# A change to a kernel

A Trainium2 kernel in raw Bass. Each change is traced through the code before it is run; then its result is given, and at the end why.

## The inputs

From the reference program:

~~~python
kernel_name = 'mk_perceiver_d2_seqx_r8_82b5a5'
~~~

The reference program's inputs, by name, type and shape:

~~~text
x: float32 [2, 128, 128]
ctx_1024: float32 [2, 2048, 128]
fside_BxSxS2_0: float32 [2, 128, 2048]
mask_1xSxS2_if1: int32 [1, 128, 2048]
mask_BxSxS2_ik1: int32 [2, 128, 2048]
L0_xattn_Wq: float32 [128, 128]
L0_xattn_bq: float32 [128]
L0_xattn_Wk: float32 [128, 128]
L0_xattn_bk: float32 [128]
L0_xattn_Wv: float32 [128, 128]
L0_xattn_bv: float32 [128]
L0_xattn_Wo: float32 [128, 128]
L0_xattn_bo: float32 [128]
L0_attn_W_write: float32 [128, 128]
L0_attn_W_read: float32 [128, 128]
L0_attn_decay: float32 []
L0_attn_log_alpha: float32 []
L0_ffn_w_gate: float32 [8, 128]
L0_ffn_w_fc: float32 [8, 64, 128]
L0_ffn_w_proj: float32 [8, 128, 64]
L1_xattn_wq_k: float32 [128, 128]
L1_xattn_wq_b: float32 [128]
L1_xattn_wk_k: float32 [128, 128]
L1_xattn_wk_b: float32 [128]
L1_xattn_wv_k: float32 [128, 128]
L1_xattn_wv_b: float32 [128]
L1_xattn_wo_k: float32 [128, 128]
L1_xattn_wo_b: float32 [128]
L1_attn_W_qkv: float32 [384, 128]
L1_attn_b_qkv: float32 [384]
L1_ffn_norm_g: float32 [128]
L1_ffn_norm_b: float32 [128]
L1_ffn_slot_g: float32 [128]
L1_ffn_slot_b: float32 [128]
L1_ffn_scale: float32 [1]
L1_ffn_slot_embeds: float32 [16, 64, 128]
L1_ffn_Wg: float32 [16, 128, 256]
L1_ffn_bg: float32 [16, 256]
L1_ffn_Wu: float32 [16, 128, 256]
L1_ffn_bu: float32 [16, 256]
L1_ffn_Wd: float32 [16, 256, 128]
L1_ffn_bd: float32 [16, 128]
~~~

## The kernel

This version passes the check below. Parts that the changes do not touch are left out, as marked.

~~~python
from contextlib import ExitStack
import concourse.bass as bass
from concourse import mybir
ALU = mybir.AluOpType
ACT = mybir.ActivationFunctionType
AX_X = mybir.AxisListType.X
F32 = mybir.dt.float32
BF16 = mybir.dt.bfloat16
I32 = mybir.dt.int32
B, N, D, T = 2, 128, 128, 2048
C = T // 128
HALF = T // 2
HEADS, DH = 16, 8
PARTS = 3
ROWS = PARTS * PARTS * DH
E0, I0 = 8, 64
E1, SLOTS, F1 = 16, 64, 256
# ... lines 18 to 22 left out
ITEMS = B * HEADS
# ... lines 24 to 30 stand in the diff
THIRD = (("wq1", 128), ("wo1", 128), ("wo1_b_rows", 128), ("wqkv_t", 384), ("bv_rows", 128), ("future", 128),
# ... lines 32 to 38 stand in the diff
mask1_ready s0_psum s0_masked s0_args s0_exp pt0_psum pt0_ready o0_psum o0_ready y0_psum x_ready
# ... lines 40 to 43 left out
scores_psum scores_masked exp_ready pt_psum pt_copied pg_dve pg_pool pv_psum heads_copied heads_psum
# ... lines 45 to 51 stand in the diff
    views, at = {}, 0
    for name, n in names:
        views[name] = packed[:, at:at + n]
        at += n
    return views
def build(nc, a, out, k_dram, q_dram):
    with ExitStack() as ctx:
        def sb(name, shape, dt=F32):
# ... lines 60 to 69 stand in the diff
        ctx_t = sb("ctx_t", [128, B, T])
# ... lines 71 to 73 left out
        k_parts = sb("k_parts", [128, PARTS, B, T], BF16)
        keys = sb("keys", [ROWS, RING, T], BF16)
        queries = sb("queries", [ROWS, HEADS, B * N], BF16)
        v = sb("v", [128, B, C, D])
        lg = sb("lg", [128, 2, T])
# ... lines 79 to 84 stand in the diff
        wg = ctx_t[:, :, :].rearrange("p b t -> p (b t)").rearrange("p (e f) -> p e f", e=E1)
# ... lines 86 to 91 left out
        xn = sb("xn", [128, B, D])
# ... lines 93 to 99 left out
        t0 = sb("t0", [128, B * N])
# ... lines 101 to 107 stand in the diff
        rowc = cols[:, 16:18]
        bqbk = cols[:, 18:19]
        alpha, lgam, e1col = cols[:, 19:20], cols[:, 20:21], cols[:, 21:22]
# ... lines 111 to 117 stand in the diff
        router = sb("router", [128, 8, B * E0])
        versus = sb("versus", [128, 3, B * E0 * E0])
        ps = ctx.enter_context(nc.psum_tensor("ps", [128, 8, 512], F32))
        def wide(slot):
            return ps[:, 2 * slot:2 * slot + 2, :].rearrange("p a n -> p (a n)")
        combine = lg[:, 0, :].rearrange("p (e b n) -> p e b n", e=E1, b=B)
        combine_t = lg[:, 1, :].rearrange("p (e n) -> p e n", e=E1)
        dispatch_t = pg[:, 0, :].rearrange("p (k n) -> p k n", k=16)
        dispatch = pg[:, 1, :].rearrange("p (b n) -> p b n", b=B)
        slots_t = mask1[:, 0, :].rearrange("p (e b n) -> p e b n", e=E1, b=B)
# ... lines 128 to 134 left out
        xt2 = xnt[:, :, 1:N + 1]
# ... lines 136 to 170 stand in the diff
            sp.dma_start(wu, a["wu"]).then_inc(s["wu_in"], 16)
            sp.dma_start(wd, a["wd"]).then_inc(s["wd_in"], 16)
            sp.dma_start(bd, a["bd"]).then_inc(s["bd_in"], 16)
            for i in range(RING, ITEMS):
                sp.wait_ge(s["scores_psum"], 2 * (i - RING) + 2)
                load_keys(i)
            sp.wait_ge(s["out_ready"], 2)
            sp.dma_start(out.rearrange("b n d -> n b d"), x[4]).then_inc(s["out_saved"], 16)
            sp.wait_ge(s["out_saved"], 16)
        @block.gpsimd
        def _(pool):
            chain = [0]
            def link(ins):
                chain[0] += 1
                ins.then_inc(s["pool_chain"], 1)
                pool.wait_ge(s["pool_chain"], chain[0])
            def inverse_root(k, n=B):
                pool.wait_ge(s["var_ready"], k + 1)
                pool.tensor_tensor(rstd[:, 0:n], ve[:, 0:n], minus_half[:, 0:n], ALU.pow).then_inc(s["rstd_ready"], 1)
# ... lines 190 to 193 left out
            def split(kb):
                b, half = kb // 2, kb % 2
                part = [k_parts[:, p, b, half * HALF:(half + 1) * HALF] for p in range(PARTS)]
                rest = k_full[:, kb % 2, :]
                pool.wait_ge(s["kp_copied"], kb + 1)
                link(pool.tensor_tensor(rest, rest, part[0], ALU.subtract))
# ... lines 200 to 215 stand in the diff
                    pool.wait_ge(s["pt_copied"], 2 * i + n + 1)
                    if n == 0 and i >= 2:
                        pool.wait_ge(s["pv_psum"], i - 1)
                    g = g_t[:, i // HEADS].rearrange("p c n -> p (c n)")[:, q * 512:(q + 1) * 512]
                    pool.tensor_tensor(pg[:, i % 2, q * 512:(q + 1) * 512], pc[:, n, :], g, ALU.mult)\
                        .then_inc(s["pg_pool"], 1)
# ... lines 222 to 224 left out
        def _(act):
            act.wait_ge(s["first_in"], 16)
            act.activation(e1col, w["decay"], ACT.Exp, scale=-1.0).then_inc(s["decay_exp"], 1)
            act.activation(alpha, w["log_alpha"], ACT.Exp).then_inc(s["decay_exp"], 1)
# ... lines 229 to 241 stand in the diff
                if kb >= 2:
                    act.wait_ge(s["k_parts"], kb - 1)
                act.activation(k_full[:, kb % 2, :], wide(kb % 2), ACT.Identity, bias=w["wk1_b"])
                act.activation(k_parts[:, 0, b, half * HALF:(half + 1) * HALF], wide(kb % 2), ACT.Identity,
                               bias=w["wk1_b"]).then_inc(s["kp_copied"], 1)
            act.wait_ge(s["logits_max"], 1)
            act.activation(router[:, 2, :], router[:, 1, :], ACT.Exp).then_inc(s["router_exp"], 1)
            act.wait_ge(s["h0_psum"], 1)
# ... lines 250 to 291 stand in the diff
                    act.wait_ge(s["hmid_ready"], 2 * (e - 1))
                for k in range(2):
                    act.activation(gate_h[:, e % 2, k, :], ps[:, 4 + e % 2, k * 128:(k + 1) * 128], ACT.Gelu,
                                   bias=w["bg"][:, 2 * e + k:2 * e + k + 1]).then_inc(s["gate_ready"], 1)
        @block.vector
        def _(dve):
            chain = [0]
            def link(ins):
                chain[0] += 1
                ins.then_inc(s["dve_chain"], 1)
                dve.wait_ge(s["dve_chain"], chain[0])
            norms = [0]
            def normalise(xin, xout, k, n=B):
                for b in range(n):
                    link(dve.bn_stats(stats[:, b, :], xin[:, b, :]))
                    link(dve.bn_aggr(mv[:, b, :], stats[:, b, :]))
                dve.tensor_scalar(ve[:, 0:n], mv[:, 0:n, 1:2].rearrange("p b o -> p (b o)"), EPS, None, ALU.add)\
                   .then_inc(s["var_ready"], 1)
                dve.wait_ge(s["rstd_ready"], k + 1)
                for b in range(n):
                    ins = dve.tensor_scalar(xout[:, b, :], xin[:, b, :], mv[:, b, 0:1], rstd[:, b:b + 1],
                                            ALU.subtract, ALU.mult)
                    if n == B:
                        ins.then_inc(s["xn_ready"], 1)
                    else:
                        ins.then_inc(s["se_ready"], 1)
# ... lines 318 to 327 stand in the diff
            keep_transpose(0)
            dve.wait_ge(s["decay_exp"], 1)
            dve.tensor_scalar(e1col, e1col, 1.0, None, ALU.add).then_inc(s["decay_one"], 1)
# ... lines 331 to 336 left out
            link(dve.tensor_tensor(xb[:, :, :], x[0], w["bo_rows"].unsqueeze(1).to_broadcast([128, B, D]), ALU.add))
# ... lines 338 to 355 left out
                dve.tensor_tensor(bias0[:, o], m0c[:, o], f, ALU.mult).then_inc(s["s0_args"], 1)
# ... lines 357 to 373 left out
            def keep_values(vb):
                b, half = vb // 2, vb % 2
                dve.wait_ge(s["vp_psum"], vb + 1)
                dve.tensor_tensor(v[:, b, half * 8:half * 8 + 8, :], wide(vb % 2).rearrange("p (c d) -> p c d", c=8),
                                  w["wv1_b_rows"].unsqueeze(1).to_broadcast([128, 8, D]), ALU.add)\
                   .then_inc(s["v_ready"], 1)
            dve.wait_ge(s["v0_psum"], 1)
            dve.tensor_copy(t0[:, :], ps[:, 7, 0:256]).then_inc(s["v0_ready"], 1)
# ... lines 382 to 403 stand in the diff
                return t.rearrange("p (b e) -> p b e", b=B)
# ... lines 405 to 409 left out
            dve.tensor_tensor(by_batch(shifted), by_batch(l), over_rest(top), ALU.subtract).then_inc(s["logits_max"], 1)
# ... lines 411 to 420 left out
            link(dve.scalar_tensor_tensor(out=wts, in0=rank, scalar=1.5, in1=ex, op0=ALU.is_lt, op1=ALU.mult))
# ... lines 422 to 438 stand in the diff
            link(dve.tensor_scalar(t0[:, :], ps[:, 5, 0:256], w["wq1_b"], -S1_SCALE, ALU.add, ALU.mult))
            link(dve.tensor_copy(q_split[:, 0, :], t0[:, :]))
# ... lines 441 to 446 stand in the diff
                   .then_inc(s["set_ready"], 1)
# ... lines 448 to 460 stand in the diff
            def by_group(i, n):
                q = 2 * n
                dve.wait_ge(s["pt_psum"], 4 * i + q + 1)
                if n == 0 and i >= 2:
                    dve.wait_ge(s["pv_psum"], i - 1)
# ... lines 466 to 482 stand in the diff
            dve.wait_ge(s["wo_psum"], 1)
# ... lines 484 to 488 left out
            dve.tensor_scalar(t0[:, :], ps[:, 7, 0:256], w["bq_self"], -S0_SCALE, ALU.add, ALU.mult).then_inc(s["q2_ready"], 1)
            dve.wait_ge(s["v2_psum"], 1)
            dve.tensor_tensor(t2[:, :].rearrange("p (b n) -> p b n", b=B), ps[:, 3, 0:256].rearrange("p (b n) -> p b n", b=B),
                              w["bv_rows"].unsqueeze(1).to_broadcast([128, B, D]), ALU.add).then_inc(s["v2_ready"], 1)
            dve.wait_ge(s["cs_psum"], 1)
            for b in range(B):
                dve.tensor_tensor_reduce(lg[:, 0, b * N:(b + 1) * N], ps[:, 4, b * N:(b + 1) * N], w["future"], 1.0, FAR,
                                         ALU.add, ALU.min, m2[:, b:b + 1]).then_inc(s["cs_masked"], 1)
# ... lines 497 to 505 left out
            dve.tensor_scalar(t0[:, :], ps[:, 6, 0:256], w["norm_g"], w["norm_b"], ALU.mult, ALU.add).then_inc(s["xft_ready"], 1)
# ... lines 507 to 532 stand in the diff
                    dve.wait_ge(s["y_psum"], e - 1)
                dve.tensor_tensor(eo[:, e % 2, :], ps[:, 2 + e % 2, 0:128], bd[:, e, :], ALU.add).then_inc(s["eo_ready"], 1)
            dve.wait_ge(s["bd_in"], 16)
# ... lines 536 to 552 left out
        def _(pe):
            mm, tp = pe.matmul, pe.transpose
# ... lines 555 to 585 left out
            def project_keys(kb):
                b, half = kb // 2, kb % 2
                if kb < 2:
                    pe.wait_ge(s["s0_masked"], 3 + kb)
                else:
                    pe.wait_ge(s["kp_copied"], kb - 1)
                for n in range(2):
                    ins = mm(ps[:, 2 * half + n, :], w["wk1"],
                             ctx_t[:, b, half * HALF + n * 512:half * HALF + (n + 1) * 512], start=True, stop=True)
                ins.then_inc(s["kp_psum"], 1)
            def project_values(vb):
                b, half = vb // 2, vb % 2
                if vb < 2:
                    pe.wait_ge(s["kp_copied"], 3 + vb)
                else:
                    pe.wait_ge(s["v_ready"], vb - 1)
                for c in range(8):
                    t = (half * 8 + c) * 128
                    ins = mm(ps[:, 2 * half + c // 4, (c % 4) * 128:(c % 4 + 1) * 128], ctx_t[:, b, t:t + 128], w["wv1"],
                             start=True, stop=True)
# ... lines 606 to 612 stand in the diff
                for q in range(4):
# ... lines 614 to 616 left out
                    for n in range(4):
# ... lines 618 to 625 stand in the diff
                    ins = mm(ps[:, 6, b * N:(b + 1) * N], ctx_r[:, b, c, :], pg[:, b, c * 128:(c + 1) * 128],
                             start=(c == 0), stop=(c == C - 1))
                ins.then_inc(s["o0_psum"], 1)
# ... lines 629 to 635 stand in the diff
                ins = mm(ps[:, 7, b * N:(b + 1) * N], xt(b), w["ww_t"], start=True, stop=True)
            ins.then_inc(s["v0_psum"], 1)
# ... lines 638 to 655 stand in the diff
                ins = mm(ps[:, 7, b * E0:(b + 1) * E0], xt(b), w["wgate_t"], start=True, stop=True)
            ins.then_inc(s["rl_psum"], 1)
# ... lines 658 to 664 stand in the diff
                    at = b * 512 + k * 128
# ... lines 666 to 673 left out
            transpose_rows(3, 6)
# ... lines 675 to 689 stand in the diff
                    at = half * HALF + n * 512
                    ins = mm(ps[:, 2 * half + n, :], queries[:, h, b * N:(b + 1) * N], keys[:, i % RING, at:at + 512],
# ... lines 692 to 747 stand in the diff
            ins.then_inc(s["att_psum"], 1)
# ... lines 749 to 754 left out
            mm(ps[:, 7, 0:256], w["wqkv_t"][:, 0:128], xt2, start=True, stop=True).then_inc(s["q2_psum"], 1)
            mm(ps[:, 5, 0:256], w["wqkv_t"][:, 128:256], xt2, start=True, stop=True).then_inc(s["k2_psum"], 1)
# ... lines 757 to 774 left out
            pe.wait_ge(s["xft_ready"], 1)
# ... lines 776 to 802 stand in the diff
                    pe.wait_ge(s["gate_ready"], 2 * (e - 1))
# ... lines 804 to 838 left out
def kernel(**inputs):
# ... lines 840 to 843 left out
    def rows(vector):
# ... lines 845 to 850 stand in the diff
    select = np.zeros((128, 4, DH), f)
# ... lines 852 to 855 left out
    qkv_b = i["L1_attn_b_qkv"]
    parts = {
# ... lines 858 to 865 left out
# ... lines 866 to 882 stand in the diff
# ... lines 883 to 892 left out
    for name, array in arrays.items():
# ... lines 894 to 900 stand in the diff
    return r.results[0]["out_0"]
~~~

## The check

Each version is built for the chip and then run in the instruction-level simulator with its race detector on. The run must end, and the outputs must be finite and agree with the reference within bounds. A version can fail by a data race, a semaphore race, a deadlock, NaN or inf, wrong values, a read of memory that it has not written, or a refusal by the build. The simulator fills memory that was never written with NaN and refuses most reads of bytes that still belong to an earlier tile.

## Change 1, to the kernel above

~~~diff
--- before.py
+++ after.py
@@ -24,7 +24,8 @@
 RING = 4
 S0_SCALE = float(D) ** -0.5
 S1_SCALE = float(DH) ** -0.5
-FIRST = (("ident", 128), ("x", B * D), ("wq_t", 128), ("wk_t", 128), ("wv_t", 128), ("wo", 128), ("bo_rows", 128),
+START = (("ident", 128), ("x", B * D))
+FIRST = (("wq_t", 128), ("wk_t", 128), ("wv_t", 128), ("wo", 128), ("bo_rows", 128),
          ("bq", 1), ("bk", 1), ("bv", 1), ("decay", 1), ("log_alpha", 1), ("wk1_b", 1))
 SECOND = (("wk1", 128), ("wv1", 128), ("wv1_b_rows", 128), ("steps", 128), ("causal", 128), ("ww_t", 128), ("wr_t", 128),
           ("wgate_t", E0), ("lower", E0 * E0), ("wfc_t", E0 * I0), ("wproj_t", E0 * I0))
@@ -32,7 +33,7 @@
          ("select", 4 * DH), ("norm_g_rows", 128), ("norm_b_rows", 128), ("bg", 2 * E1), ("bu", 2 * E1),
          ("wq1_b", 1), ("bq_self", 1), ("bk_self", 1), ("norm_g", 1), ("norm_b", 1), ("slot_g", 1), ("slot_b", 1), ("scale", 1))
 SIGNALS = """
-first_in second_in third_in ctxt_in0 ctxt_in1 ctxr_in mask0_in mask1_in g_in slots_in wg_in wu_in wd_in bd_in
+start_in first_in second_in third_in ctxt_in0 ctxt_in1 ctxr_in mask0_in mask1_in g_in slots_in wg_in wu_in wd_in bd_in
 ones_set dve_chain pool_chain
 var_ready rstd_ready xn_ready xnt_psum xnt_ready
 fold_src fold_psum fold_ready qp_psum qp_ready row_psum xb_ready
@@ -45,7 +46,7 @@
 at_ready att_psum att_ready wo_psum
 q2_psum k2_psum v2_psum q2_ready k2_ready v2_ready cs_psum cs_masked cs_exp pst_psum pst_ready ys_psum
 se_rstd se_ready se_psum set_ready xf_ready xft_ready
-ln_psum ln_max combine_exp ls_psum ls_shift dispatch_exp dispatch_ready dt_psum dt_dve dt_act ct_psum ct_dve ct_act
+ln_psum ln_max combine_exp ls_psum ls_max dispatch_exp dispatch_ready dt_psum dt_dve ct_psum ct_dve ct_act
 sl_psum sl_dve sl_act g_psum u_psum gate_ready hmid_ready eo_psum eo_ready y_psum out_ready out_saved
 """.split()
 def columns(packed, names):
@@ -60,10 +61,11 @@
             return ctx.enter_context(nc.sbuf_tensor(name, shape, dt))
         s = {name: ctx.enter_context(nc.semaphore(name)) for name in SIGNALS}
         keys_in = [s[f"keys_in{i}"] for i in range(RING)]
+        start = sb("start", [128, sum(n for _, n in START)])
         first = sb("first", [128, sum(n for _, n in FIRST)])
-        second = sb("second", [128, sum(n for _, n in SECOND)])
+        second = sb("second", [128, T])
         third = sb("third", [128, sum(n for _, n in THIRD)])
-        w = {**columns(first, FIRST), **columns(second, SECOND), **columns(third, THIRD)}
+        w = {**columns(start, START), **columns(first, FIRST), **columns(second, SECOND), **columns(third, THIRD)}
         ident = w["ident"]
         ones = sb("ones", [128, 128])
         minus_half = sb("minus_half", [128, 8])
@@ -79,6 +81,7 @@
         pg = sb("pg", [128, 2, T])
         pc = sb("pc", [128, 2, 512])
         se_t = sb("se_t", [128, NS])
+        ring = [lg[:, 0, :], lg[:, 1, :], second[:, :]]
         mask0 = g_t[:, 1].rearrange("p c n -> p (c n)")
         k_full = g_t[:, 0].rearrange("p (u c) n -> p u (c n)", u=2)
         se = pc[:, :, :].rearrange("p a (k d) -> p (a k) d", d=D)
@@ -101,7 +104,7 @@
         t1 = sb("t1", [128, B * N])
         t2 = sb("t2", [128, B * N])
         q_split = sb("q_split", [128, PARTS, B * N], BF16)
-        heads_sb = sb("heads_sb", [128, 512])
+        heads_sb = sb("heads_sb", [128, 256])
         cols = sb("cols", [128, 96])
         m0 = cols[:, 0:4]
         flag, nflag, bias0, m0c, den0, rinv0 = (cols[:, 4 + 2 * i:6 + 2 * i] for i in range(6))
@@ -111,7 +114,7 @@
         m2, den2, rinv2 = cols[:, 22:24], cols[:, 24:26], cols[:, 26:28]
         m_c, den_c, rinv_c = cols[:, 28:30], cols[:, 30:32], cols[:, 32:34]
         sg, sbias = cols[:, 34:35], cols[:, 35:36]
-        mn = cols[:, 36:40]
+        mn = cols[:, 72:78]
         d_max, d_sum = cols[:, 40:56], cols[:, 56:72]
         den1 = sb("den1", [128, ITEMS])
         rinv1 = sb("rinv1", [128, ITEMS])
@@ -136,35 +139,36 @@
         block = ctx.enter_context(nc.Block())
         @block.sync
         def _(sp):
+            sp.dma_start(start[:, :], a["start"]).then_inc(s["start_in"], 16)
             sp.dma_start(first[:, :], a["first"]).then_inc(s["first_in"], 16)
             sp.dma_start(ctx_t[:, 0, :], a["ctx_t"][:, 0, :]).then_inc(s["ctxt_in0"], 16)
             sp.dma_start(mask0.bitcast(I32), a["mask0"]).then_inc(s["mask0_in"], 16)
             sp.dma_start(ctx_t[:, 1, :], a["ctx_t"][:, 1, :]).then_inc(s["ctxt_in1"], 16)
-            sp.dma_start(second[:, :], a["second"]).then_inc(s["second_in"], 16)
+            sp.dma_start(second[:, 0:sum(n for _, n in SECOND)], a["second"]).then_inc(s["second_in"], 16)
             sp.dma_start(ctx_r[:, :, :, :], a["ctx_r"]).then_inc(s["ctxr_in"], 16)
             sp.dma_start(se, a["slots"]).then_inc(s["slots_in"], 16)
             sp.dma_start(third[:, :], a["third"]).then_inc(s["third_in"], 16)
             sp.dma_start(mask1[:, :, :].bitcast(I32), a["mask1"]).then_inc(s["mask1_in"], 16)
             for b in range(B):
                 sp.wait_ge(s["k_parts"], 2 * b + 2)
-                sp.dma_start(k_dram[b].rearrange("a r t -> r a t"), k_parts[:, :, b, :]).then_inc(s["k_saved"], 16)
+                for p in range(PARTS):
+                    sp.dma_start(k_dram[b, :, p], k_parts[:, p, b, :]).then_inc(s["k_saved"], 16)
             sp.wait_ge(s["s0_masked"], 4)
             sp.dma_start(g_t[:, :, :, :], a["g_t"]).then_inc(s["g_in"], 16)
             def load_keys(i):
                 b, h = i // HEADS, i % HEADS
-                for r in range(PARTS):
-                    sp.dma_start(keys[24 * r:24 * r + 24, i % RING, :], k_dram[b, :, DH * h:DH * h + DH, :])\
-                      .then_inc(keys_in[i % RING], 16)
-            sp.wait_ge(s["k_saved"], 32)
+                sp.dma_start(keys[:, i % RING, :], k_dram[b, h].rearrange("p d t -> (p d) t").unsqueeze(0)
+                             .to_broadcast([PARTS, PARTS * DH, T])).then_inc(keys_in[i % RING], 16)
+            sp.wait_ge(s["k_saved"], 16 * B * PARTS)
             for i in range(RING):
                 load_keys(i)
             sp.wait_ge(s["q_parts"], 1)
-            sp.dma_start(q_dram.rearrange("a r n -> r a n"), q_split[:, :, :]).then_inc(s["q_saved"], 16)
+            sp.dma_start(q_dram.rearrange("r p n -> p r n"), q_split[:, :, :]).then_inc(s["q_saved"], 16)
             sp.wait_ge(s["q_saved"], 16)
             for r in range(PARTS):
-                for p in range(PARTS):
-                    sp.dma_start(queries[24 * r + 8 * p:24 * r + 8 * p + 8, :, :],
-                                 q_dram[r].rearrange("(h d) n -> d h n", d=DH)).then_inc(s["queries_in"], 16)
+                sp.dma_start(queries[24 * r:24 * r + 24, :, :],
+                             q_dram[r].rearrange("(d h) n -> d (h n)", d=DH).unsqueeze(0)
+                             .to_broadcast([PARTS, DH, HEADS * B * N])).then_inc(s["queries_in"], 16)
             sp.wait_ge(s["vp_psum"], 4)
             sp.dma_start(wg, a["wg"]).then_inc(s["wg_in"], 16)
             sp.wait_ge(s["o0_psum"], 2)
@@ -200,16 +204,16 @@
                 link(pool.tensor_scalar(part[1], rest, 1.0, 0.0, ALU.mult, ALU.add))
                 pool.tensor_tensor(part[2], rest, part[1], ALU.subtract).then_inc(s["k_parts"], 1)
             split(0)
+            inverse_root(1)
             split(1)
-            inverse_root(1)
+            inverse_root(2)
             split(2)
-            inverse_root(2, 8)
-            split(3)
-            inverse_root(3)
-            inverse_root(4)
             pool.wait_ge(s["mask1_in"], 16)
             pool.tensor_scalar(mask1[:, :, :], mask1[:, :, :].bitcast(I32), -MASKED, MASKED, ALU.mult, ALU.add)\
                 .then_inc(s["mask1_ready"], 1)
+            inverse_root(3)
+            split(3)
+            inverse_root(4, 8)
             pool.wait_ge(s["g_in"], 16)
             for i in range(ITEMS):
                 for n, q in enumerate((1, 3)):
@@ -229,13 +233,13 @@
             act.wait_ge(s["decay_one"], 1)
             act.activation(lgam, e1col, ACT.Ln).then_inc(s["decay_log"], 1)
             act.wait_ge(s["decay_log"], 1)
+            for b in range(B):
+                act.wait_ge(s["s0_args"], b + 1)
+                act.activation(lg[:, b, :], lg[:, b, :], ACT.Exp, bias=bias0[:, b:b + 1], scale=nflag[:, b:b + 1],
+                               accum_out=den0[:, b:b + 1]).then_inc(s["s0_exp"], 1)
             act.wait_ge(s["second_in"], 16)
             act.wait_ge(s["decay_one"], 2)
             act.activation(w["steps"], w["steps"], ACT.Exp, scale=lgam).then_inc(s["decay_log"], 1)
-            for b in range(B):
-                act.wait_ge(s["s0_args"], b + 1)
-                act.activation(lg[:, b, :], lg[:, b, :], ACT.Exp, bias=bias0[:, b:b + 1], scale=nflag[:, b:b + 1],
-                               accum_out=den0[:, b:b + 1]).then_inc(s["s0_exp"], 1)
             for kb in range(4):
                 b, half = kb // 2, kb % 2
                 act.wait_ge(s["kp_psum"], kb + 1)
@@ -250,42 +254,48 @@
             act.activation(hid, ps[:, 4:6, :].rearrange("p a n -> p (a n)"), ACT.Gelu).then_inc(s["gelu0_ready"], 1)
             def exponentials(i):
                 act.wait_ge(s["scores_masked"], 2 * i + 2)
-                act.activation(lg[:, i % 2, :], lg[:, i % 2, :], ACT.Exp, bias=mn[:, 2 * (i % 2) + 1:2 * (i % 2) + 2],
+                act.activation(ring[i % 3], ring[i % 3], ACT.Exp, bias=mn[:, 2 * (i % 3) + 1:2 * (i % 3) + 2],
                                scale=-1.0, accum_out=den1[:, i:i + 1]).then_inc(s["exp_ready"], 1)
+            def copy_quarter(i, n):
+                act.wait_ge(s["pt_psum"], 4 * i + 2 * n + 2)
+                if i > 0:
+                    act.wait_ge(s["pg_pool"], 2 * (i - 1) + n + 1)
+                act.activation(pc[:, n, :], ps[:, 7 if n else 5, :], ACT.Copy).then_inc(s["pt_copied"], 1)
+            def copy_heads(g):
+                act.wait_ge(s["pv_psum"], 2 * g + 2)
+                if g:
+                    act.wait_ge(s["heads_psum"], g)
+                act.activation(heads_sb[:, :], ps[:, 6, 0:256], ACT.Copy).then_inc(s["heads_copied"], 1)
             exponentials(0)
             for i in range(ITEMS):
-                for n in range(2):
-                    act.wait_ge(s["pt_psum"], 4 * i + 2 * n + 2)
-                    if i > 0:
-                        act.wait_ge(s["pg_pool"], 2 * (i - 1) + n + 1)
-                    act.activation(pc[:, n, :], ps[:, 5, :], ACT.Copy).then_inc(s["pt_copied"], 1)
                 if i + 1 < ITEMS:
                     exponentials(i + 1)
-                if i % 4 == 0 and i:
-                    act.wait_ge(s["pv_psum"], i)
-                    act.activation(heads_sb[:, :], ps[:, 6, :], ACT.Copy).then_inc(s["heads_copied"], 1)
-            act.wait_ge(s["pv_psum"], ITEMS)
-            act.wait_ge(s["heads_psum"], ITEMS // 4 - 1)
-            act.activation(heads_sb[:, :], ps[:, 6, :], ACT.Copy).then_inc(s["heads_copied"], 1)
+                copy_quarter(i, 0)
+                if i % 2 and i >= 3:
+                    copy_heads((i - 3) // 2)
+                copy_quarter(i, 1)
+            copy_heads(ITEMS // 2 - 1)
             act.wait_ge(s["k2_psum"], 1)
             act.activation(t1[:, :], ps[:, 5, 0:256], ACT.Identity, bias=w["bk_self"]).then_inc(s["k2_ready"], 1)
             for b in range(B):
                 act.wait_ge(s["cs_masked"], b + 1)
                 act.activation(lg[:, 0, b * N:(b + 1) * N], lg[:, 0, b * N:(b + 1) * N], ACT.Exp, bias=m2[:, b:b + 1],
                                scale=-1.0, accum_out=den2[:, b:b + 1]).then_inc(s["cs_exp"], 1)
+            for g in range(4):
+                act.wait_ge(s["ls_max"], g + 1)
+                for t in range(4 * g, 4 * g + 4):
+                    ins = act.activation(dispatch_t[:, t, :], ps[:, 4 + g, (t % 4) * N:(t % 4 + 1) * N], ACT.Exp,
+                                         bias=d_max[:, t:t + 1], accum_out=d_sum[:, t:t + 1])
+                ins.then_inc(s["dispatch_exp"], 1)
             for b in range(B):
                 act.wait_ge(s["ln_max"], b + 1)
-                act.activation(combine[:, :, b, :], wide(b).rearrange("p (e n) -> p e n", e=E1), ACT.Exp, bias=m_c[:, b:b + 1],
-                               accum_out=den_c[:, b:b + 1]).then_inc(s["combine_exp"], 1)
-            act.wait_ge(s["ls_shift"], 1)
-            act.activation(pg[:, 0, :], pg[:, 0, :], ACT.Exp).then_inc(s["dispatch_exp"], 1)
-            act.wait_ge(s["ct_psum"], 1)
-            act.activation(lg[:, 1, 1024:2048], wide(3), ACT.Copy).then_inc(s["ct_act"], 1)
-            act.wait_ge(s["dt_psum"], 1)
-            act.activation(dispatch[:, 1, :], wide(1), ACT.Copy).then_inc(s["dt_act"], 1)
+                act.activation(combine[:, :, b, :], wide(b).rearrange("p (e n) -> p e n", e=E1), ACT.Exp,
+                               bias=m_c[:, b:b + 1], accum_out=den_c[:, b:b + 1]).then_inc(s["combine_exp"], 1)
             act.wait_ge(s["sl_psum"], 2)
             act.activation(slots_t[:, :, 1, :], wide(1).rearrange("p (e n) -> p e n", e=E1), ACT.Copy)\
                .then_inc(s["sl_act"], 1)
+            act.wait_ge(s["ct_psum"], 2)
+            act.activation(lg[:, 1, 1024:2048], wide(3), ACT.Copy).then_inc(s["ct_act"], 1)
             for e in range(E1):
                 act.wait_ge(s["g_psum"], e + 1)
                 if e >= 2:
@@ -318,10 +328,11 @@
             def keep_transpose(k):
                 dve.wait_ge(s["xnt_psum"], k + 1)
                 dve.tensor_copy(xt2, ps[:, 6, 0:256].rearrange("p (b n) -> p b n", b=B)).then_inc(s["xnt_ready"], 1)
+            dve.wait_ge(s["start_in"], 16)
+            normalise(x[0], xn, 0)
             dve.wait_ge(s["first_in"], 16)
             dve.tensor_tensor(t2[:, 0:1], w["bq"], w["bk"], ALU.mult).then_inc(s["fold_src"], 1)
             dve.tensor_scalar(wob[:, :], w["wo"], w["bv"], None, ALU.mult).then_inc(s["fold_src"], 1)
-            normalise(x[0], xn, 0)
             dve.wait_ge(s["fold_psum"], 1)
             dve.tensor_copy(folds[:, 0:387], ps[:, 7, 0:387]).then_inc(s["fold_ready"], 1)
             dve.wait_ge(s["ones_set"], 2)
@@ -382,22 +393,15 @@
             dve.wait_ge(s["st_psum"], 1)
             dve.tensor_tensor(t1[:, :].rearrange("p (b n) -> p b n", b=B), ps[:, 4, 0:256].rearrange("p (b n) -> p b n", b=B),
                               w["steps"].unsqueeze(1).to_broadcast([128, B, N]), ALU.mult).then_inc(s["sm_ready"], 1)
-            keep_values(0)
             dve.wait_ge(s["rd_psum"], 1)
             dve.tensor_copy(t2[:, :], ps[:, 5, 0:256]).then_inc(s["rd_ready"], 1)
-            keep_values(1)
             dve.wait_ge(s["ro_psum"], 1)
             link(dve.scalar_tensor_tensor(out=xb[:, :, :].rearrange("p b d -> p (b d)"), in0=ps[:, 6, 0:256], scalar=alpha,
                                           in1=xn[:, :, :].rearrange("p b d -> p (b d)"), op0=ALU.mult, op1=ALU.add))
             link(dve.tensor_tensor(x[2][:, :, :], x[1][:, :, :], xb[:, :, :], ALU.add))
-            dve.wait_ge(s["slots_in"], 16)
-            dve.wait_ge(s["third_in"], 16)
-            normalise(se, se, 2, 8)
-            link(dve.tensor_tensor(sg, w["slot_g"], w["scale"], ALU.mult))
-            link(dve.tensor_tensor(sbias, w["slot_b"], w["scale"], ALU.mult))
-            normalise(x[2], xn, 3)
+            normalise(x[2], xn, 2)
             keep_transpose(2)
-            keep_values(2)
+            keep_values(0)
             l, shifted, ex, rank, wts, gates = (router[:, i, :] for i in (0, 1, 2, 3, 4, 5))
             pair, top = router[:, 6, 0:B], router[:, 7, 0:B]
             def by_batch(t):
@@ -422,17 +426,19 @@
             link(dve.tensor_reduce(pair, by_batch(wts), AX_X, ALU.add))
             link(dve.reciprocal(pair, pair))
             link(dve.tensor_tensor(by_batch(gates), by_batch(wts), over_rest(pair), ALU.mult))
+            keep_values(1)
             dve.wait_ge(s["gelu0_ready"], 1)
             dve.tensor_tensor(hid.rearrange("p (g i) -> p g i", i=I0), hid.rearrange("p (g i) -> p g i", i=I0),
                               gates.unsqueeze(2).to_broadcast([128, B * E0, I0]), ALU.mult).then_inc(s["hw_ready"], 1)
-            keep_values(3)
+            keep_values(2)
             for b in range(B):
                 dve.wait_ge(s["ht_psum"], b + 1)
                 dve.tensor_copy(lg[:, 1, b * 512:(b + 1) * 512], ps[:, 6 + b, :]).then_inc(s["ht_ready"], 1)
             dve.wait_ge(s["f0_psum"], 1)
             link(dve.tensor_tensor(x[3][:, :, :].rearrange("p b d -> p (b d)"), ps[:, 4, 0:256],
                                    x[2][:, :, :].rearrange("p b d -> p (b d)"), ALU.add))
-            normalise(x[3], xn, 4)
+            dve.wait_ge(s["third_in"], 16)
+            normalise(x[3], xn, 3)
             keep_transpose(3)
             link(dve.tensor_tensor(xb[:, :, :], x[3][:, :, :], w["wo1_b_rows"].unsqueeze(1).to_broadcast([128, B, D]), ALU.add))
             dve.wait_ge(s["q1_psum"], 1)
@@ -441,6 +447,11 @@
             link(dve.tensor_tensor(t0[:, :], t0[:, :], q_split[:, 0, :], ALU.subtract))
             link(dve.tensor_copy(q_split[:, 1, :], t0[:, :]))
             dve.tensor_tensor(q_split[:, 2, :], t0[:, :], q_split[:, 1, :], ALU.subtract).then_inc(s["q_parts"], 1)
+            keep_values(3)
+            dve.wait_ge(s["slots_in"], 16)
+            normalise(se, se, 4, 8)
+            link(dve.tensor_tensor(sg, w["slot_g"], w["scale"], ALU.mult))
+            link(dve.tensor_tensor(sbias, w["slot_b"], w["scale"], ALU.mult))
             for n in range(2):
                 dve.wait_ge(s["se_psum"], n + 1)
                 dve.tensor_scalar(se_t[:, n * 512:(n + 1) * 512], ps[:, 6 + n, :], sg, sbias, ALU.mult, ALU.add)\
@@ -448,13 +459,13 @@
             dve.wait_ge(s["mask1_ready"], 1)
             dve.wait_ge(s["g_in"], 16)
             def mask_scores(i, half):
-                b, slot = i // HEADS, 2 * (i % 2) + half
+                b, slot = i // HEADS, 2 * (i % 3) + half
                 dve.wait_ge(s["scores_psum"], 2 * i + half + 1)
-                if half == 0 and i >= 2:
-                    dve.wait_ge(s["pt_psum"], 4 * (i - 1))
+                if half == 0 and i >= 3:
+                    dve.wait_ge(s["pt_psum"], 4 * (i - 2))
                 if half:
                     dve.wait_ge(s["scores_masked"], 2 * i + 1)
-                dve.tensor_tensor_reduce(lg[:, i % 2, half * HALF:(half + 1) * HALF], wide(half),
+                dve.tensor_tensor_reduce(ring[i % 3][:, half * HALF:(half + 1) * HALF], wide(half),
                                          mask1[:, b, half * HALF:(half + 1) * HALF], 1.0,
                                          mn[:, slot - 1:slot] if half else FAR, ALU.add, ALU.min, mn[:, slot:slot + 1])\
                    .then_inc(s["scores_masked"], 1)
@@ -466,17 +477,18 @@
                 g = g_t[:, i // HEADS].rearrange("p c n -> p (c n)")[:, q * 512:(q + 1) * 512]
                 dve.tensor_tensor(pg[:, i % 2, q * 512:(q + 1) * 512], ps[:, 4, :], g, ALU.mult)\
                    .then_inc(s["pg_dve"], 1)
-            mask_scores(0, 0)
-            mask_scores(0, 1)
+            for i in range(2):
+                mask_scores(i, 0)
+                mask_scores(i, 1)
             for i in range(ITEMS):
                 for n in range(2):
-                    if i + 1 < ITEMS:
-                        mask_scores(i + 1, n)
+                    if i + 2 < ITEMS:
+                        mask_scores(i + 2, n)
                     by_group(i, n)
             dve.wait_ge(s["exp_ready"], ITEMS)
             link(dve.reciprocal(rinv1[:, :], den1[:, :]))
-            dve.wait_ge(s["heads_psum"], ITEMS // 4)
-            dve.tensor_tensor(t0[:, :].rearrange("p (i d) -> p i d", d=DH), ps[:, 7, 0:256].rearrange("p (i d) -> p i d", d=DH),
+            dve.wait_ge(s["heads_psum"], ITEMS // 2)
+            dve.tensor_tensor(t0[:, :].rearrange("p (i d) -> p i d", d=DH), ps[:, 6, 256:512].rearrange("p (i d) -> p i d", d=DH),
                               rinv1[:, :].unsqueeze(2).to_broadcast([128, ITEMS, DH]), ALU.mult).then_inc(s["at_ready"], 1)
             dve.wait_ge(s["att_psum"], 1)
             dve.tensor_copy(t1[:, :], ps[:, 4, 0:256]).then_inc(s["att_ready"], 1)
@@ -507,26 +519,32 @@
             link(dve.tensor_tensor(xb[:, :, :], xn[:, :, :], w["norm_g_rows"].unsqueeze(1).to_broadcast([128, B, D]), ALU.mult))
             dve.tensor_tensor(xb[:, :, :], xb[:, :, :], w["norm_b_rows"].unsqueeze(1).to_broadcast([128, B, D]), ALU.add)\
                .then_inc(s["xf_ready"], 1)
-            dve.wait_ge(s["ls_psum"], 1)
-            lsp = ps[:, 4:8, :].rearrange("p a (k n) -> p (a k) n", n=N)
-            link(dve.tensor_reduce(d_max, lsp, AX_X, ALU.max))
-            dve.tensor_tensor(dispatch_t, lsp, d_max.unsqueeze(2).to_broadcast([128, 16, N]), ALU.subtract)\
-               .then_inc(s["ls_shift"], 1)
+            for g in range(4):
+                dve.wait_ge(s["ls_psum"], g + 1)
+                dve.tensor_reduce(d_max[:, 4 * g:4 * g + 4], ps[:, 4 + g, :].rearrange("p (t n) -> p t n", n=N), AX_X, ALU.max,
+                                  negate=True).then_inc(s["ls_max"], 1)
             for b in range(B):
                 dve.wait_ge(s["ln_psum"], b + 1)
                 dve.tensor_reduce(m_c[:, b:b + 1], wide(b), AX_X, ALU.max, negate=True).then_inc(s["ln_max"], 1)
-            dve.wait_ge(s["dispatch_exp"], 1)
-            link(dve.tensor_reduce(d_sum, dispatch_t, AX_X, ALU.add))
-            link(dve.reciprocal(d_sum, d_sum))
-            dve.tensor_tensor(dispatch_t, dispatch_t, d_sum.unsqueeze(2).to_broadcast([128, 16, N]), ALU.mult)\
-               .then_inc(s["dispatch_ready"], 1)
+            def keep_dispatch(g):
+                dve.wait_ge(s["dt_psum"], g + 1)
+                dve.tensor_copy(dispatch.rearrange("p b (k n) -> p k b n", n=128)[:, 2 * g:2 * g + 2],
+                                ps[:, 4 + g, :].rearrange("p (k b n) -> p k b n", k=2, b=B)).then_inc(s["dt_dve"], 1)
+            for g in range(4):
+                dve.wait_ge(s["dispatch_exp"], g + 1)
+                group = slice(4 * g, 4 * g + 4)
+                link(dve.reciprocal(d_sum[:, group], d_sum[:, group]))
+                dve.tensor_tensor(dispatch_t[:, group, :], dispatch_t[:, group, :],
+                                  d_sum[:, group].unsqueeze(2).to_broadcast([128, 4, N]), ALU.mult)\
+                   .then_inc(s["dispatch_ready"], 1)
+                if g:
+                    keep_dispatch(g - 1)
+            keep_dispatch(3)
+            dve.wait_ge(s["sl_psum"], 1)
+            dve.tensor_copy(slots_t[:, :, 0, :], wide(0).rearrange("p (e n) -> p e n", e=E1)).then_inc(s["sl_dve"], 1)
             dve.wait_ge(s["ct_psum"], 1)
             dve.tensor_copy(lg[:, 1, 0:1024], wide(2)).then_inc(s["ct_dve"], 1)
-            dve.wait_ge(s["dt_psum"], 1)
-            dve.tensor_copy(dispatch[:, 0, :], wide(0)).then_inc(s["dt_dve"], 1)
             link(dve.reciprocal(rinv_c, den_c))
-            dve.wait_ge(s["sl_psum"], 1)
-            dve.tensor_copy(slots_t[:, :, 0, :], wide(0).rearrange("p (e n) -> p e n", e=E1)).then_inc(s["sl_dve"], 1)
             def add_down_bias(e):
                 dve.wait_ge(s["eo_psum"], e + 1)
                 if e >= 2:
@@ -606,7 +624,6 @@
                 ins.then_inc(s["vp_psum"], 1)
             pe.wait_ge(s["second_in"], 16)
             project_keys(0)
-            project_keys(1)
             pe.wait_ge(s["ctxr_in"], 16)
             for b in range(B):
                 pe.wait_ge(s["s0_exp"], b + 1)
@@ -618,8 +635,6 @@
                         c = 4 * q + n
                         ins = tp(ps[:, 4 + t % 2, n * 128:(n + 1) * 128], lg[:, b, c * 128:(c + 1) * 128], ident)
                     ins.then_inc(s["pt0_psum"], 1)
-                if b == 0:
-                    project_keys(2)
                 for c in range(C):
                     if c % 4 == 0:
                         pe.wait_ge(s["pt0_ready"], 4 * b + c // 4 + 1)
@@ -629,7 +644,7 @@
                 pe.wait_ge(s["o0_ready"], b + 1)
                 mm(ps[:, 7, b * N:(b + 1) * N], t1[:, b * N:(b + 1) * N], folds[:, 128:256], start=True, stop=True)\
                     .then_inc(s["y0_psum"], 1)
-            project_keys(3)
+            project_keys(1)
             transpose_rows(1, 2)
             pe.wait_ge(s["xnt_ready"], 2)
             for b in range(B):
@@ -638,18 +653,18 @@
             for b in range(B):
                 ins = mm(ps[:, 4, b * N:(b + 1) * N], xnt[:, b, 0:N], xt(b), start=True, stop=True)
             ins.then_inc(s["st_psum"], 1)
-            project_values(0)
+            project_keys(2)
             pe.wait_ge(s["v0_ready"], 1)
             pe.wait_ge(s["sm_ready"], 1)
             for b in range(B):
                 ins = mm(ps[:, 5, b * N:(b + 1) * N], t0[:, b * N:(b + 1) * N], t1[:, b * N:(b + 1) * N], start=True, stop=True)
             ins.then_inc(s["rd_psum"], 1)
-            project_values(1)
             pe.wait_ge(s["rd_ready"], 1)
             for b in range(B):
                 ins = mm(ps[:, 6, b * N:(b + 1) * N], t2[:, b * N:(b + 1) * N], w["wr_t"], start=True, stop=True)
             ins.then_inc(s["ro_psum"], 1)
-            project_values(2)
+            project_keys(3)
+            project_values(0)
             transpose_rows(2, 4)
             pe.wait_ge(s["xnt_ready"], 3)
             for b in range(B):
@@ -658,7 +673,8 @@
             for b in range(B):
                 ins = mm(ps[:, 4 + b, :], xt(b), w["wfc_t"], start=True, stop=True)
             ins.then_inc(s["h0_psum"], 1)
-            project_values(3)
+            project_values(1)
+            project_values(2)
             pe.wait_ge(s["hw_ready"], 1)
             for b in range(B):
                 for k in range(4):
@@ -675,15 +691,11 @@
             pe.wait_ge(s["xnt_ready"], 4)
             pe.wait_ge(s["third_in"], 16)
             mm(ps[:, 5, 0:256], w["wq1"], xt2, start=True, stop=True).then_inc(s["q1_psum"], 1)
-            pe.wait_ge(s["se_ready"], 8)
-            for n in range(2):
-                for k in range(4):
-                    ins = tp(ps[:, 6 + n, k * 128:(k + 1) * 128], se[:, 4 * n + k, :], ident)
-                ins.then_inc(s["se_psum"], 1)
+            project_values(3)
             def scores(i, half):
                 b, h = i // HEADS, i % HEADS
                 if half == 0:
-                    pe.wait_ge(keys_in[i % RING], 48 * (i // RING + 1))
+                    pe.wait_ge(keys_in[i % RING], 16 * (i // RING + 1))
                 if i >= 1:
                     pe.wait_ge(s["scores_masked"], 2 * i + half - 1)
                 for n in range(2):
@@ -692,56 +704,62 @@
                              start=True, stop=True)
                 ins.then_inc(s["scores_psum"], 1)
             def transpose_quarter(i, q):
+                bank = (4, 5, 4, 7)[q]
                 if q == 0:
                     pe.wait_ge(s["exp_ready"], i + 1)
-                t = 2 * i + q // 2
-                if t >= 1:
-                    pe.wait_ge(s["pt_copied" if q % 2 else "pg_dve"], t)
+                if bank == 4 and (i or q):
+                    pe.wait_ge(s["pg_dve"], 2 * i + q // 2)
+                elif bank != 4 and i:
+                    pe.wait_ge(s["pt_copied"], 2 * (i - 1) + q // 2 + 1)
                 for n in range(4):
                     c = 4 * q + n
-                    ins = tp(ps[:, 4 + q % 2, n * 128:(n + 1) * 128], lg[:, i % 2, c * 128:(c + 1) * 128], ident)
+                    ins = tp(ps[:, bank, n * 128:(n + 1) * 128], ring[i % 3][:, c * 128:(c + 1) * 128], ident)
                 ins.then_inc(s["pt_psum"], 1)
             def weigh_values(i):
                 b, h = i // HEADS, i % HEADS
-                if i % 4 == 0 and i:
-                    pe.wait_ge(s["heads_copied"], i // 4)
+                if i % 2 == 0 and i:
+                    pe.wait_ge(s["heads_copied"], i // 2)
                 for q in range(4):
                     pe.wait_ge(s["pg_pool" if q % 2 else "pg_dve"], 2 * i + q // 2 + 1)
                     for j in range(4):
                         c = 4 * q + j
-                        ins = mm(ps[32 * j:32 * j + 32, 6, (h % 4) * 128:(h % 4 + 1) * 128],
+                        ins = mm(ps[32 * j:32 * j + 32, 6, (h % 2) * 128:(h % 2 + 1) * 128],
                                  v[:, b, c, 32 * (h // 4):32 * (h // 4) + 32], pg[:, i % 2, c * 128:(c + 1) * 128],
                                  start=(q == 0), stop=(q == 3))
                 ins.then_inc(s["pv_psum"], 1)
             def gather_heads(g):
                 pe.wait_ge(s["heads_copied"], g + 1)
-                for n in range(4):
-                    i = 4 * g + n
-                    ins = mm(ps[:, 7, i * DH:(i + 1) * DH], heads_sb[:, n * 128:(n + 1) * 128],
-                             w["select"][:, n * DH:(n + 1) * DH], start=True, stop=True)
+                for n in range(2):
+                    i = 2 * g + n
+                    ins = mm(ps[:, 6, 256 + i * DH:256 + (i + 1) * DH], heads_sb[:, n * 128:(n + 1) * 128],
+                             w["select"][:, (i % 4) * DH:(i % 4 + 1) * DH], start=True, stop=True)
                 ins.then_inc(s["heads_psum"], 1)
-            pe.wait_ge(s["queries_in"], 16 * 9)
+            pe.wait_ge(s["se_ready"], 8)
+            for n in range(2):
+                for k in range(4):
+                    ins = tp(ps[:, 6 + n, k * 128:(k + 1) * 128], se[:, 4 * n + k, :], ident)
+                ins.then_inc(s["se_psum"], 1)
+            pe.wait_ge(s["queries_in"], 16 * PARTS)
             pe.wait_ge(s["v_ready"], 4)
+            for i in range(3):
+                scores(i, 0)
+                scores(i, 1)
             pe.wait_ge(s["set_ready"], 2)
-            scores(0, 0)
-            scores(0, 1)
-            scores(1, 0)
-            scores(1, 1)
             for i in range(ITEMS):
                 transpose_quarter(i, 0)
                 transpose_quarter(i, 1)
-                if i + 2 < ITEMS:
-                    scores(i + 2, 0)
+                if i + 3 < ITEMS:
+                    scores(i + 3, 0)
                 transpose_quarter(i, 2)
                 transpose_quarter(i, 3)
-                if i + 2 < ITEMS:
-                    scores(i + 2, 1)
+                if i + 3 < ITEMS:
+                    scores(i + 3, 1)
                 if i >= 1:
                     weigh_values(i - 1)
-                if i % 4 == 1 and i > 4:
-                    gather_heads(i // 4 - 1)
+                if i % 2 and i >= 3:
+                    gather_heads((i - 3) // 2)
             weigh_values(ITEMS - 1)
-            gather_heads(ITEMS // 4 - 1)
+            gather_heads(ITEMS // 2 - 1)
             pe.wait_ge(s["at_ready"], 1)
             for b in range(B):
                 ins = tp(ps[:, 4, b * N:(b + 1) * N], t0[:, b * N:(b + 1) * N], ident)
@@ -776,27 +794,28 @@
             for k in range(8):
                 ins = mm(ps[:, 4 + k // 2, (k % 2) * 256:(k % 2 + 1) * 256], se_t[:, k * 128:(k + 1) * 128], t0[:, :],
                          start=True, stop=True)
-            ins.then_inc(s["ls_psum"], 1)
+                if k % 2:
+                    ins.then_inc(s["ls_psum"], 1)
             for b in range(B):
                 for n in range(2):
                     ins = mm(ps[:, 2 * b + n, :], t0[:, b * N:(b + 1) * N], se_t[:, n * 512:(n + 1) * 512], start=True, stop=True)
                 ins.then_inc(s["ln_psum"], 1)
+            for g in range(4):
+                pe.wait_ge(s["dispatch_ready"], g + 1)
+                for t in range(4):
+                    ins = tp(ps[:, 4 + g, t * 128:(t + 1) * 128], dispatch_t[:, 4 * g + t, :], ident)
+                ins.then_inc(s["dt_psum"], 1)
+            pe.wait_ge(s["xf_ready"], 1)
             pe.wait_ge(s["combine_exp"], 2)
-            pe.wait_ge(s["ls_shift"], 1)
-            for e in range(E1):
-                ins = tp(ps[:, 4 + e // 4, (e % 4) * 128:(e % 4 + 1) * 128], combine[:, e, :, :].rearrange("p b n -> p (b n)"), ident)
-            ins.then_inc(s["ct_psum"], 1)
-            pe.wait_ge(s["dispatch_ready"], 1)
-            for k in range(8):
-                for b in range(B):
-                    ins = tp(ps[:, 2 * b + k // 4, (k % 4) * 128:(k % 4 + 1) * 128], dispatch_t[:, 2 * k + b, :], ident)
-            ins.then_inc(s["dt_psum"], 1)
-            pe.wait_ge(s["xf_ready"], 1)
-            for b in range(B):
-                pe.wait_ge(s["dt_act" if b else "dt_dve"], 1)
+            pe.wait_ge(s["dt_dve"], 4)
+            for b in range(B):
                 for n in range(2):
                     ins = mm(ps[:, 2 * b + n, :], xb[:, b, :], dispatch[:, b, n * 512:(n + 1) * 512], start=True, stop=True)
                 ins.then_inc(s["sl_psum"], 1)
+            for e in range(E1):
+                ins = tp(ps[:, 4 + e // 4, (e % 4) * 128:(e % 4 + 1) * 128], combine[:, e, :, :].rearrange("p b n -> p (b n)"), ident)
+                if e % 8 == 7:
+                    ins.then_inc(s["ct_psum"], 1)
             def up(e):
                 rhs = slots_t[:, e, :, :]
                 if e >= 2:
@@ -845,6 +864,8 @@
         return np.broadcast_to(vector.reshape(1, -1), (128, vector.size))
     def col(vector):
         return vector.reshape(128, 1)
+    def by_width(matrix):
+        return matrix.reshape(-1, HEADS, DH).transpose(0, 2, 1).reshape(-1, 128)
     f = np.float32
     j, p = np.arange(N)[:, None], np.arange(N)[None, :]
     e, o = np.arange(E0)[:, None], np.arange(E0)[None, :]
@@ -866,17 +887,18 @@
         "wgate_t": i["L0_ffn_w_gate"].T, "lower": rows((o < e).astype(f).reshape(-1)),
         "wfc_t": i["L0_ffn_w_fc"].reshape(E0 * I0, D).T,
         "wproj_t": i["L0_ffn_w_proj"].transpose(0, 2, 1).reshape(4, 128, D).transpose(1, 0, 2).reshape(128, 4 * D),
-        "wq1": i["L1_xattn_wq_k"], "wo1": i["L1_xattn_wo_k"], "wo1_b_rows": rows(i["L1_xattn_wo_b"]),
+        "wq1": by_width(i["L1_xattn_wq_k"]), "wo1": i["L1_xattn_wo_k"], "wo1_b_rows": rows(i["L1_xattn_wo_b"]),
         "wqkv_t": i["L1_attn_W_qkv"].T, "bv_rows": rows(qkv_b[256:384]),
         "future": np.where(p > j, f(CAUSAL), f(0)).astype(f), "select": select.reshape(128, 4 * DH),
         "norm_g_rows": rows(i["L1_ffn_norm_g"]), "norm_b_rows": rows(i["L1_ffn_norm_b"]),
         "bg": i["L1_ffn_bg"].reshape(2 * E1, 128).T, "bu": i["L1_ffn_bu"].reshape(2 * E1, 128).T,
-        "wq1_b": col(i["L1_xattn_wq_b"]), "bq_self": col(qkv_b[0:128]), "bk_self": col(qkv_b[128:256]),
+        "wq1_b": col(by_width(i["L1_xattn_wq_b"][None])[0]), "bq_self": col(qkv_b[0:128]), "bk_self": col(qkv_b[128:256]),
         "norm_g": col(i["L1_ffn_norm_g"]), "norm_b": col(i["L1_ffn_norm_b"]), "slot_g": col(i["L1_ffn_slot_g"]),
         "slot_b": col(i["L1_ffn_slot_b"]), "scale": rows(i["L1_ffn_scale"]),
     }
     c = i["ctx_1024"]
     arrays = {
+        "start": np.concatenate([parts[n] for n, _ in START], axis=1),
         "first": np.concatenate([parts[n] for n, _ in FIRST], axis=1),
         "second": np.concatenate([parts[n] for n, _ in SECOND], axis=1),
         "third": np.concatenate([parts[n] for n, _ in THIRD], axis=1),
@@ -894,7 +916,7 @@
         feeds[f"in_{name}"] = array = np.ascontiguousarray(array)
         aps[name] = nc.dram_tensor(f"in_{name}", array.shape, mybir.dt.from_np(array.dtype), kind="ExternalInput").ap()
     out = nc.dram_tensor("out_0", (B, N, D), F32, kind="ExternalOutput").ap()
-    k_dram = nc.dram_tensor("k_dram", (B, PARTS, 128, T), BF16, kind="Internal").ap()
+    k_dram = nc.dram_tensor("k_dram", (B, HEADS, PARTS, DH, T), BF16, kind="Internal").ap()
     q_dram = nc.dram_tensor("q_dram", (PARTS, 128, B * N), BF16, kind="Internal").ap()
     build(nc, aps, out, k_dram, q_dram)
     r = run(nc, [feeds], core_ids=[0])
~~~

### Trace

1. Hunks in order.
- START/FIRST: `ident` and `x` go to a new buffer `start` with semaphore `start_in`.
- SIGNALS: `ls_shift` becomes `ls_max`; `dt_act` goes.
- `second` widens to T columns and becomes the third slot of `ring`.
- `heads_sb` shrinks to 256 columns; `mn` moves to `cols[:, 72:78]`.
- SP: per-part key saves, broadcast key and query loads, new counts.
- Pool: splits, inverse roots and the mask are reordered.
- ACT: `steps` exp moves after `s0_exp`; three score slots; copies from banks 5 and 7; heads in pairs; grouped dispatch exps.
- DVE: normalise order, `keep_values` order, masks two items ahead, grouped dispatch.
- PE: projections moved, banks (4,5,4,7), heads result in bank 6, ct after sl.
- Host: `by_width`, `start` array, `k_dram` layout.

2. Does `start` always land before use? DVE waits `start_in` before `normalise(x[0], xn, 0)`, and `fold_src` and every `xn_ready` come after that on DVE. The transposes of normalised rows use `ident` behind those. The first PE lines are left out. Nothing printed reads `start` earlier.

3. Space: SECOND is 7*128 + 8 + 64 + 512 + 512 = 1992 columns, so 56 are added (224 bytes), while `heads_sb` loses 1024 bytes. The footprint falls. `mn` at 72:78 lies past `d_sum` 56:72 and inside 96.

4. Keys. `k_dram[b, :, p]` is [16,8,T] from 128 partitions, so partition 8h+d goes to (h,p,d). The load repeats `(p d) t` three times over 72 rows: row 24r+8p+d, as before. Dimension counts differ from the destination, but the old load paired [24,T] with [3,8,T]. `k_saved` reaches 6*16 = 96 = `16 * B * PARTS`. `keys_in` gets 16 per load; PE waits `16 * (i // RING + 1)`.

5. Queries. `by_width` puts channel 8h+d in column 16d+h, for weight and bias alike. `"(d h) n -> d (h n)"` gives row d, head h, which matches. Block r takes three copies of `q_dram[r]`; 3*16 = `16 * PARTS`.

6. Can ring slot 2 overwrite live weights? `mask_scores(2, 0)` is the first write. On DVE it follows `keep_values(3)`, which waited `vp_psum` 4, the last `wv1` matmul; `wfc_t`, `wproj_t` and the key projections are earlier on PE. The ACT write of `steps` is earlier too. Both halves are written before the exp, so the 56 unloaded columns are never read raw. Closed.

7. Pool order against DVE: `inverse_root` 1, 2, 3, 4(8) match x[1], x[2], x[3], `se`. Root 1 needs split(0), so `kp_copied` 1: PE `project_keys(0)`, then ACT after both `s0_exp`. Root 2 needs split(1), so `kp_copied` 2: PE issues `project_keys(1)` before `transpose_rows(1, 2)`. PE `project_keys(3)` waits `kp_copied` 2. ACT copy 3 waits `k_parts` 2, given before root 2. Values 0 waits 3 and values 1 waits 4; both copies precede the router exp on ACT. No cycle. `decay_one` 2 and the `decay_log` waits are in left-out lines.

8. DVE values: `keep_values(0)` after `keep_transpose(2)`; PE has values 0 before that transpose. `keep_values(1)` follows the router, and PE issues values 1 after h0. Values 2 waits `v_ready` 1 and values 3 waits 2; both come before the corresponding wait on DVE can block. `keep_values(3)` needs `vp_psum` 4, after q1. `third_in` is waited before x[3].

9. Score pipeline. `scores(i, half)` waits `scores_masked` 2i+half-1, exactly mask (i-1, half). The start: scores 0, 1, 2 need masks up to 4; DVE gives four before its loop. `mask_scores(3, 0)` waits `pt_psum` 4, the transposes of item 0 in that slot. Middle, trip 10: scores(13,0) waits 25 = mask(12,0), first on DVE in trip 10. `exponentials(11)` needs 24 = mask(11,1), from DVE trip 9. All exist.

10. Banks. Quarter 2 of item i waits `pg_dve` 2i+1; quarter 0 waits 2i. Bank 5 waits `pt_copied` 2i-1, bank 7 waits 2i. ACT copy n=1 reads bank 7 after `pt_psum` 4i+4. The earlier users of 6 and 7, the `se` transposes, are closed by `set_ready` 2. After the loop, bank 7's last ACT read precedes `pg_pool` 64, which `weigh_values(31)` waits for.

11. Heads share bank 6. Does a `start` damage either side? The Trainium skill's PSUM page says `first_mm` clears bits of the whole bank by quadrant but not data. No accumulation is open when `gather_heads` runs, and its results are single matmuls. ACT reads columns 0:256 after `pv_psum` 2g+2; PE next touches bank 6 in `weigh_values(2g+2)`, behind `heads_copied` g+1. First trip: i=3, ACT copies g=0 with pv 2 (weigh 1 in PE trip 2). Last: trip 31 copies g=14, weigh 30 waits 15; the final copy waits `heads_psum` 15. DVE waits 16 in all. `select` uses i%4 = h%4.

12. Dispatch. `ls_psum` rises once per bank. DVE negated maxima and ACT exps work on different banks, since each `ls_max` follows DVE's read. The exp with `bias=d_max[:, t:t + 1]` and the sum equal the former shift. PE transposes group g into 4+g after `dispatch_ready`. In `keep_dispatch` t = 4g+2(k%2)+b lands at `dispatch[:, b, k*128]`. `rinv_c` reads `den_c`: DVE waited `sl_psum` 1, which PE gives after `combine_exp` 2. Closed.

13. sl in banks 0-3 after `combine_exp` 2; ct in banks 4-7 after `dt_dve` 4. Copies wait `ct_psum` 1 for banks 4, 5 and 2 for banks 6, 7.

14. New exposure: the ct copies now follow the sl copies on both DVE and ACT. Gate e=0 writes bank 4, which DVE's ct copy reads. If PE waited only `sl_dve` and `sl_act` there, the old order covered it and the new one would not. The waits for `ct_dve` and `ct_act` lie in left-out lines 804-838. The old ct copies also had to be waited for before `combine_t` is read, but the place is unseen. This stays open, without a fault shown.

15. Weighing: every printed count and bank agrees. The riskiest printed access is ring slot 2 over `second`, closed by `keep_values(3)` waiting `vp_psum` 4. The remaining risk is a bank race at step 14, with a hidden `decay_log` wait a lesser one. The forecast is a pass.

Verdict before the run: it passes the check (chance of passing: 77 in 100).

### Result

The version passed the check.

## Why change 1 passed

A near version failed with a data race:

~~~text
PsumBankConflict: PSUM bank conflict (core 0): PE WRITE(ps) and the earlier DVE READ(ps) both use PSUM bank 2, partitions 0-31, and nothing orders them: the earlier instruction is DVE instruction #109 and engine PE is only synchronized with DVE instructions through #108.
Prior Instruction I-999 : DVE TensorTensor wait:S[vp_psum]>=4 out=[dt.float32@v_set+3072:[[4096, 128], [1, 1024]]] in=[dt.float32@ps_set+1024:[[4096, 128], [1, 1024]], dt.float32@second_set+256:[[2048, 128], [0, 8], [1, 128]]] op=AluOpType.add  update:S[v_ready]++1
[cut]
~~~

From that version to this one:

~~~diff
--- before.py
+++ after.py
@@ -735,8 +735,4 @@
                              w["select"][:, (i % 4) * DH:(i % 4 + 1) * DH], start=True, stop=True)
                 ins.then_inc(s["heads_psum"], 1)
-            pe.wait_ge(s["queries_in"], 16 * PARTS)
-            for i in range(2):
-                scores(i, 0)
-                scores(i, 1)
             pe.wait_ge(s["se_ready"], 8)
             for n in range(2):
@@ -744,7 +740,9 @@
                     ins = tp(ps[:, 6 + n, k * 128:(k + 1) * 128], se[:, 4 * n + k, :], ident)
                 ins.then_inc(s["se_psum"], 1)
-            scores(2, 0)
-            scores(2, 1)
+            pe.wait_ge(s["queries_in"], 16 * PARTS)
             pe.wait_ge(s["v_ready"], 4)
+            for i in range(3):
+                scores(i, 0)
+                scores(i, 1)
             pe.wait_ge(s["set_ready"], 2)
             for i in range(ITEMS):
~~~

The fragile place is where banks 0 to 3 pass from the value projections to the scores. The change moves `keep_values(3)` late on DVE: it reads `wide(1)`, banks 2 and 3, after the `q_parts` increment. `scores(0, 1)` writes those same banks. `scores` waits only for `keys_in`, and for `scores_masked` once `i >= 1`, so item 0 has no wait of its own on that read.

What keeps it right is that `pe.wait_ge(s["v_ready"], 4)` stands ahead of `for i in range(3):`, as does the wait for `se_ready` 8, whose increments come after that read on DVE. The fourth `v_ready` increment is attached to that DVE read.

In the near version PE issued `scores(0, …)` and `scores(1, …)` behind the `queries_in` wait but ahead of the `v_ready` one. The message gives the DVE half: I-999, waiting `vp_psum` >= 4, reading from `ps_set+1024`, which is bank 2, with PE synchronized only through #108. The message does not name the PE write, but the code leaves only `scores(0, 1)`: from item 1 on, the `scores_masked` waits put PE behind `keep_values(3)`, and the `se` transposes write banks 6 and 7. The PSUM page supplies the rule: two engines on one bank and quadrant must be ordered by a semaphore.

The new order also puts the `se` transposes first. In the near version `scores(1, 0)` needed `scores_masked` 1, while DVE reaches its first mask only after `se_psum`, which PE would have raised later. That is a deadlock by the code; the message shown reports only the race.

On a chip. No chip run of this version is shown, and a pass in the simulator leaves that open.

The trace in hindsight. The outcome was right, but the deciding handover was not examined: step 10 closes only banks 6 and 7 (with `set_ready` 2) and banks 4, 5 and 7 inside the loop, and step 8 follows `keep_values(3)` no further than `vp_psum` 4. Nowhere is `v_ready` 4 named as a guard of banks 2 and 3. Step 15 ranked `ring` slot 2 as the riskiest access instead; its ordering is sound.

Step 9's counts hold: `scores(2, 1)` needs 4, and DVE makes four masks before its loop.

Steps 7 and 14 left doubts on unseen lines: the second `decay_one` increment and the later `decay_log` waits (ACT's own waits for `decay_one` 2 and `decay_log` 1 are printed, which step 7 does not say), and the `ct_dve` and `ct_act` waits before bank 4 is rewritten. The pass settles those for the simulator only.

To carry over. When a PSUM evacuation is moved later on one engine, list the next matmul into those banks and find ahead of it a wait that covers that evacuation: for example on its own semaphore, on one that a later compute instruction of that engine raises, or on one raised by another engine after it has waited for the evacuation. When work is issued earlier in a queue, also check that its waits do not depend on something later in the same queue.
